# A change to a kernel

A Trainium2 kernel in raw Bass. Each change is traced through the code before it is run; then its result is given, and at the end why.

## The inputs

From the reference program:

~~~python
kernel_name = 'mk_gnn_preln_d2_gnn_r8_9d28d5'
~~~

The reference program's inputs, by name, type and shape:

~~~text
x: float32 [3125, 512]
src: int32 [50000]
dst: int32 [50000]
L0_gnn_Wq: float32 [512, 512]
L0_gnn_bq: float32 [512]
L0_gnn_Wk: float32 [512, 512]
L0_gnn_bk: float32 [512]
L0_gnn_Wo: float32 [512, 512]
L0_gnn_bo: float32 [512]
L1_gnn_W1: float32 [512, 512]
L1_gnn_b1: float32 [512]
L1_gnn_W2: float32 [512, 512]
L1_gnn_b2: float32 [512]
~~~

## The kernel

This version passes the check below. Parts that the changes do not touch are left out, as marked.

~~~python
def build(nc, io):
    import concourse.bass as bass
    from concourse import mybir
    from contextlib import ExitStack
    F32, F32R, BF16, F16, I32 = mybir.dt.float32, mybir.dt.float32r, mybir.dt.bfloat16, mybir.dt.float16, mybir.dt.int32
    ALU, ACT, AX = mybir.AluOpType, mybir.ActivationFunctionType, mybir.AxisListType
    N, D = io["x"].shape
    E = io["src"].shape[0]
    H = 8
    DH = D // H
    WIN = 125
    NW = N // WIN
    EP = 125
    EI = E // EP
    KC = D // 128
    CT = 17
# ... lines 17 to 20 left out
    GTAB = GMAX + 2
# ... lines 22 to 32 left out
    HALF = 1024
    assert N == NW * WIN and E == EP * EI and EI <= COLS and E + CAP <= 128 * COLS and NW % 2 == 1 and N < 2 ** SHIFT
    ctx = ExitStack()
    with ctx:
        def sb(name, shape, dt=F32):
            return ctx.enter_context(nc.sbuf_tensor(name, shape, dt))
        def sem(name):
            return ctx.enter_context(nc.semaphore(name))
# ... lines 41 to 49 left out
        late_rows = sb("late_rows", [128, 2, CT, D], F32R)
# ... lines 51 to 55 left out
        HD, HH = D // 2, H // 2
# ... lines 57 to 66 left out
        with ExitStack() as under_hot:
            node = under_hot.enter_context(nc.sbuf_tensor("node", [128, 4352], F32))
        ohT, near_lists = sb("ohT", [WIN, CAP], F32R), sb("near_lists", [WIN, CAP])
        nrow = node[0:WIN, 0:1024].rearrange("p (b d) -> p b d", b=2)
# ... lines 71 to 77 left out
        with ExitStack() as under_late_oh:
            oh = under_late_oh.enter_context(nc.sbuf_tensor("oh", [128, 2, CT, WIN], F32))
        late_oh = sb("late_oh", [128, 2, CT, WIN], F32R)
# ... lines 81 to 98 left out
        oh_sum = junk[:, 0, 0:2 * WIN].rearrange("p (b n) -> p b n", b=2)
        HEADED = [(1, 2, 0), (3, 4, 1), (7, 2, 2)]
        HEADS = sum(k for _, k, _ in HEADED)
        HEAD_AT = {t: n for n, t in enumerate(t for t0, k, _ in HEADED for t in range(t0, t0 + k))}
# ... lines 103 to 106 left out
        heads = sb("heads", [128, HEADS, D], F32R)
# ... lines 108 to 110 left out
        acc, win_out = (v[:, 0:D] for v in kept_sums)
        kept_den = [v[:, D:D + H] for v in kept_sums]
        bias = (acc, win_out)
# ... lines 114 to 158 left out
        ones = sb("ones", [128, 128])
        iota_i = arena[:, 4 * COLS:4 * COLS + 128].bitcast(I32)
        iota = sb("iota", [128, 128])
# ... lines 162 to 164 left out
        wide = [ctx.enter_context(nc.psum_tensor(f"wide{i}", [128, HALF], F32)) for i in range(2)]
        wide.append(ctx.enter_context(nc.psum_tensor("wide2", [128, HALF], F32)))
        turn = [wide[2][:, i * 512:(i + 1) * 512] for i in range(2)]
        sums = ctx.enter_context(nc.psum_tensor("sums", [128, 1024], F32))
        halves = sums[0:WIN, :].rearrange("p (u c) -> p u c", u=2)[:, :, 0:HD + HH]
        denp, accp = [halves[:, :, 0:HH], halves[:, :, HD:HD + HH]], [halves[:, :, HH:HH + HD], halves[:, :, 0:HD]]
        tiny = sums[:, 512 + HD + HH:1024]
        ends_T = turn[0][0:H, 0:256].rearrange("p (k n) -> p k n", k=2)
# ... lines 173 to 180 stand in the diff
        table_rows = sums[0:1, 0:2 * len(KEPT) * GTAB]
        assert 2 * len(KEPT) * GTAB <= 512
        turned_keys = [sums[:, 0:COLS], sums[:, COLS:2 * COLS]]
        bias_parts = sem("bias_parts")
        XG = 5
        XT = NW // XG
        COUNTED = 5
        NORMS = [(0, 1), (1, 2), (2, XG)]
        ROOTS_AT, NORM_AT = {1: 1, 6: 2}, {3: 1, 8: 2}
        ROW_SPLIT = [(0, 112), (112, WIN)]
        x_in, w_in, bias_in, ends_in = [sem(f"x_in{n}") for n in range(XG)], sem("w_in"), sem("bias_in"), sem("ends_in")
# ... lines 192 to 204 left out
        def node_sems(p, *more):
            return {n: sem(f"{p}_{n}") for n in ("turn_ready", "col_ready", "sum_ready", "out_ready", "out_free", "step", *more)}
        s1, s3, s5 = node_sems("qk", "turn_free", "row_ready", "k_ready"), node_sems("wo", "turn_free", "sum_free", "q_step"), node_sems("fin", "row_free", "sum_free")
        store1 = [sem("store1_0"), sem("store1_1")]
        STORE1 = 2 * 16 * len(ROW_SPLIT)
# ... lines 210 to 215 left out
        load5 = [sem("load5_0"), sem("load5_1")]
# ... lines 217 to 219 left out
        KEY_TURNS = [(238, 1), (251, 0), (271, 0), (286, 0)]
        PARTS = [(0, 3), (3, 4), (7, 5), (12, CT - 12)]
        head_made, tail_made = sem("head_made"), sem("tail_made")
        PART = [max(n for n, (t0, k) in enumerate(PARTS) if t0 <= t) for t in range(CT)]
        def chunk_sems(p):
            s = {n: sem(f"{p}_{n}") for n in ("idx_ready", "decode", "oh_ready", "step",
                                              "acc_ready", "out_free")}
            if p == "ag":
                s["pk_free"], s["acc_free"] = sem("ag_pk_free"), sem("ag_acc_free")
# ... lines 229 to 231 left out
            s["rows_in"] = [[sem(f"{p}_rows_in{b}_{n}") for n in range(len(PARTS))] for b in range(2)]
            s["rows_free"] = [sem(f"{p}_rows_free{n}") for n in range(len(PARTS))]
            last = "store" if p == "at" else "kept"
            s[last] = sem(f"{p}_{last}")
            return s
        at, ag = chunk_sems("at"), chunk_sems("ag")
# ... lines 238 to 250 left out
        MERGE = 3
# ... lines 252 to 259 left out
        STEPS, FLAG_STEPS = 2 * len(Q_GROUPS) + 9, 5
        SEG_STEP, PASSED_STEP, RES_STEP, LINKED_STEP = STEPS - 7, STEPS - 4, STEPS - 1, FLAG_STEPS - 1
        passed = {n: sem(f"{n}_passed") for n in ("sp", "pool", "dve", "pe")}
# ... lines 263 to 277 left out
        def given(eng, condition, body):
            if condition is True:
                body()
            elif condition is not False:
                with eng.If(condition):
                    body()
        def within(g, count):
            return True if isinstance(g, int) and g < NW else g < count
# ... lines 286 to 291 left out
        def chunks(eng, count, body):
            def pair(i):
                for b in range(2):
                    given(eng, within(i * 2 + b, count), lambda: body(i * 2 + b, b, i))
            rounds(eng, count, pair)
        def pipeline(eng, count, full, tail):
            def pair(i):
                for b in range(2):
                    g = i * 2 + b
                    sure = within(g, count)
                    given(eng, sure, lambda: full(g, b, i))
                    if sure is not True:
                        with eng.If(g == count):
                            tail(g, b, i)
            rounds(eng, count + 1, pair)
# ... lines 307 to 313 left out
        def _(sp):
# ... lines 315 to 327 left out
            def stored_qk(t):
                hold(sp, "sp", store1[t % 2], (t // 2 + 1) * STORE1)
                sp.sem_inc(s1["out_free"], 1)
# ... lines 331 to 360 left out
            def load_q(g, b):
                row = sp.value_load(chunk_i[0:1, 0, 1, bass.ds(g + LAG, 1)], min_val=0, max_val=N - WIN)
                hold(sp, "sp", q_free, g + 1)
                for p0, p1 in ROW_SPLIT:
                    sp.dma_start(q_win[p0:p1, b, :, :].bitcast(F32), qtab[bass.ds(row + p0, p1 - p0), :, :]).then_inc(q_in[b], 16)
            def store_window(n, b, made, stored, meanwhile=lambda: None):
                row = sp.value_load(chunk_i[0:1, 0, 1, bass.ds(n, 1)], min_val=0, max_val=N - WIN)
                hold(sp, "sp", merge_step, made * MERGE)
                for p0, p1 in ROW_SPLIT:
                    sp.dma_start(attn_tab[bass.ds(row + p0, p1 - p0), :], kept_sums[b][p0:p1, :]).then_inc(at["store"], 16)
                meanwhile()
                hold(sp, "sp", at["store"], stored * (16 * len(ROW_SPLIT)))
                sp.sem_inc(at["out_free"], 1)
# ... lines 374 to 384 left out
            def attend(g, b, i):
                load_chunk(0, at, g + 2, b)
                load_q(g + 1, 1 - b)
                if isinstance(g, int) and g == BO_AT:
                    sp.dma_start(bo_rows[:, :], io["bo"].partition_broadcast(WIN)).then_inc(bias_in, 16)
                given(sp, g >= LAG, lambda: store_window(g, b, g + 1, g + 1))
# ... lines 391 to 400 left out
            def attend_last(g, b, i):
# ... lines 402 to 407 left out
                for n in range(2):
                    load_chunk(1, ag, n, n)
# ... lines 410 to 414 left out
            sp.sem_inc(at["store"], LAG * 16 * len(ROW_SPLIT))
            pipeline(sp, count, attend, attend_last)
# ... lines 417 to 422 left out
            count1 = chunk_count(sp, 1)
            sp.wait_ge(s3["sum_ready"], NW)
            sp.dma_start(w_sb[:, 0, :, :], io["W2T"].rearrange("(c p) d -> p c d", p=128)).then_inc(w_in, 16)
            def load_rows(n, b):
                row = sp.value_load(chunk_i[0:1, 1, 1, bass.ds(n + LAG, 1)], min_val=0, max_val=N - WIN)
                hold(sp, "sp", s5["row_free"], n + 1)
                for p0, p1 in ROW_SPLIT:
                    sp.dma_start(nrow[p0:p1, b, :], h2tab[bass.ds(row + p0, p1 - p0), :]).then_inc(load5[b], 16)
            def store_out(n, b):
                row = sp.value_load(chunk_i[0:1, 1, 1, bass.ds(n + LAG, 1)], min_val=0, max_val=N - WIN)
                hold(sp, "sp", s5["out_ready"], n + 1)
                for p0, p1 in ROW_SPLIT:
                    sp.dma_start(io["out"][bass.ds(row + p0, p1 - p0), :], nout[p0:p1, b, 0, :]).then_inc(store5, 16)
                hold(sp, "sp", store5, (n + 1) * (16 * len(ROW_SPLIT)))
                sp.sem_inc(s5["out_free"], 1)
            load_chunk(1, ag, 2, 0)
            for b in range(2):
                sp.wait_ge(store4[b], 16 * ((NW + 1 - b) // 2))
            load_rows(0, 0)
# ... lines 442 to 449 stand in the diff
                gp.memset(key[:, j, 0, :], float(PADKEY)).then_inc(pool_step, 1)
            gp.iota(bit_i[:, 0, :], pattern=[[0, 7]], base=0, channel_multiplier=1).then_inc(pool_step, 1)
            gp.iota(bit_i[:, 1, :], pattern=[[1, 7]], base=0, channel_multiplier=0).then_inc(pool_step, 1)
            gp.wait_ge(pool_step, 4)
            gp.sem_inc(consts, 1)
            gp.memset(ident[:, :], 0.0).then_inc(pool_step, 1)
            gp.memset(ones[:, :], 1.0).then_inc(pool_step, 1)
            gp.memset(padkey[:, :], PADKEY).then_inc(pool_step, 1)
            gp.iota(iota_i[:, :], pattern=[[1, 128]], base=0, channel_multiplier=0).then_inc(pool_step, 1)
            gp.iota(limit_i[:, :], pattern=[[CAP, E // CAP + 1]], base=0, channel_multiplier=0).then_inc(pool_step, 1)
# ... lines 460 to 462 left out
            gp.tensor_copy(iota[:, :], iota_i[:, :]).then_inc(pool_step, 1)
            gp.tensor_copy(limit[:, :], limit_i[:, :]).then_inc(pool_step, 1)
            gp.wait_ge(pool_step, 9 + 1 + 2)
            gp.tensor_scalar(minus[:, :], ident[0:WIN, 0:WIN], -1.0, None, ALU.mult).then_inc(pool_step, 1)
            gp.wait_ge(pool_step, 9 + 1 + 2 + 1)
            gp.sem_inc(consts, 1)
            def gather(s, tab, into, g, b, first=0, end=CT):
                if first == 0:
                    hold(gp, "pool", s["idx_ready"], g + 1)
                for t in range(first, end):
                    if t == PARTS[PART[t]][0]:
                        hold(gp, "pool", s["rows_free"][PART[t]], g + 1)
# ... lines 475 to 490 left out
            def compare(t, b):
                hot = gp.tensor_scalar(oh[:, b, t, :], iota[:, 0:WIN], loc[:, b, t + 1:t + 2], None, ALU.is_equal)
# ... lines 493 to 496 left out
            def attend(g, b, i):
                gp.wait_ge(at["decode"], g * 4 + 4)
                hold(gp, "pool", at["acc_ready"], g + 1)
# ... lines 500 to 509 left out
                more = within(g + 1, count)
                given(gp, more, gather_and_compare)
# ... lines 512 to 514 left out
            chunks(gp, count, attend)
            gp.wait_ge(sort_ready, 2)
            count1 = chunk_count(gp, 1)
            SCALED_AHEAD = 4
            def scale_rows(t):
# ... lines 520 to 523 left out
                gp.tensor_tensor(v, v, attn_rows[:, t, D:D + H].unsqueeze(2).to_broadcast([WIN, H, DH]), ALU.mult).then_inc(rows_scaled, 1)
            for t in range(SCALED_AHEAD):
                scale_rows(t)
            def store_h2(t, b, i):
                if t + SCALED_AHEAD < NW:
                    scale_rows(t + SCALED_AHEAD)
                hold(gp, "pool", s3["out_ready"], t + 1)
                gp.dma_start(h2tab[bass.ds(t * WIN, WIN), :], nout[:, b, 0, :]).then_inc(store4[b], 16)
            def stored_h2(t, b, i):
                hold(gp, "pool", store4[b], i * 16 + 16)
                gp.sem_inc(s3["out_free"], 1)
# ... lines 535 to 537 left out
        def _(act):
# ... lines 539 to 545 left out
            def turned(t, b, i, s, ring, n=1):
                act.wait_ge(s["turn_ready"], t + 1)
                act.activation(ncol[:, b, :, :], turn[b][:, 0:KC * WIN].rearrange("p (c n) -> p c n", c=KC), ACT.Copy).then_inc(s["col_ready"], 1)
# ... lines 549 to 568 left out
            def second_part(t):
                act.wait_ge(rest_ready, t + 1)
                act.activation(part_stage[t % STAGES][:, 1, :], wide[t % 2][0:WIN, 0:D], ACT.Copy).then_inc(s1["out_ready"], 1)
# ... lines 572 to 574 left out
            def zero_part(n):
                if n < ZERO_PARTS:
                    size = CT * D // ZERO_PARTS
                    act.activation(last_rows[:, n * size:(n + 1) * size], zero[:, 0:1].to_broadcast([128, size]), ACT.Copy).then_inc(consts, 1)
                elif n == ZERO_PARTS:
                    act.activation(last_oh, zero[:, 0:1].to_broadcast([128, CT * WIN]), ACT.Copy).then_inc(consts, 1)
# ... lines 581 to 585 left out
            for t in range(NW):
# ... lines 587 to 594 left out
                act.wait_ge(s1["out_free"], t + 1)
# ... lines 596 to 598 left out
                act.activation(k_stage[t % STAGES], wide[t % 2][0:WIN, D:2 * D], ACT.Copy)
# ... lines 600 to 603 left out
                act.wait_ge(s1["sum_ready"], t + 1)
                act.activation(part_stage[t % STAGES][:, 0, :], wide[t % 2][0:WIN, 0:D], ACT.Copy).then_inc(part_ready, 1)
            second_part(NW - 1)
            count = chunk_count_after(act, 0)
            def messages(g, b, t0, t1, ready):
                for t in range(t0, t1):
                    for h in range(H):
                        last = act.activation(msgs[:, t, h // HH, h % HH * DH:(h % HH + 1) * DH], rows[:, 1 - b, t, h * DH:(h + 1) * DH],
                                              ACT.Copy, scale=den_in[1 - b][:, t, h // HH, h % HH:h % HH + 1])
                    last.then_inc(ready, 1)
            def scale_sums(g, b):
# ... lines 615 to 618 left out
                act.wait_ge(at["out_free"], g + 1)
                for h in range(H):
                    last = act.activation(kept_sums[1 - b][:, h * DH:(h + 1) * DH], kept_sums[b][:, h * DH:(h + 1) * DH], ACT.Copy, scale=alpha[:, 1 - b, h:h + 1])
                last.then_inc(acc_scaled, 1)
# ... lines 623 to 628 left out
            def one(g, b, i):
# ... lines 630 to 635 left out
                act.sem_inc(at["rows_free"][1], 1)
                messages(g, b, 8, EARLY, act_msg_ready)
                act.wait_ge(at["acc_ready"], g + 1)
                messages(g, b, EARLY, 13, act_msg_ready)
                act.wait_ge(act_msg_ready, g * (CT - MT) + 12 - MT)
                act.sem_inc(at["rows_free"][2], 1)
                messages(g, b, 13, CT, act_msg_ready)
                act.wait_ge(act_msg_ready, (g + 1) * (CT - MT))
                act.sem_inc(at["rows_free"][3], 1)
                scale_sums(g, b)
            def last(g, b, i):
                weights(g, b)
                act.wait_ge(at["acc_ready"], g + 1)
                messages(g, b, TT, CT, act_tail_ready)
                scale_sums(g, b)
            pipeline(act, count, one, last)
            def h2(t, b, i):
# ... lines 653 to 655 left out
                act.wait_ge(s3["out_free"], t + 1)
                act.activation(nout[:, b, 0, :], x_sb[:, bass.ds(t, 1), :].rearrange("p a d -> p (a d)"), ACT.Relu,
                               bias=shift[:, b:b + 1], scale=rstd[:, b:b + 1]).then_inc(s3["out_ready"], 1)
            def h2_turned(t, b, i):
                act.activation(spare[:, :], ones[0:1, 0:1], ACT.Sqrt).then_inc(table_in, 1)
                act.wait_ge(table_in, t + 1)
                turned(t, b, i, s3, 2)
            ahead(act, NW, 2, h2_turned, h2)
            count1 = chunk_count_after(act, 1)
            def fin_turned(k, n, free):
                act.wait_ge(s5["turn_ready"], n)
                act.sem_inc(free, 1)
                act.activation(ncol[:, k, :, :], turn[k][:, 0:KC * WIN].rearrange("p (c n) -> p c n", c=KC), ACT.Copy).then_inc(s5["col_ready"], 1)
            fin_turned(0, 1, s5["row_free"])
            def make_heads(n, g, b, i):
                t0, k, part = HEADED[n]
                act.wait_ge(ag["rows_in"][b][part], (i + 1) * PARTS[part][1] * 16)
                act.wait_ge(ag["rows_free"][part], g + 2)
                act.activation(heads[:, HEAD_AT[t0]:HEAD_AT[t0] + k, :], late_rows[:, b, t0:t0 + k, :].bitcast(F32), ACT.Copy)
                for t in range(t0, t0 + k):
                    m = g * HEADS + HEAD_AT[t]
                    if not isinstance(m, int) or m >= 2:
                        act.wait_ge(tail_made, m - 1)
# ... lines 679 to 703 stand in the diff
            for n in range(len(PARTS)):
                pe.sem_inc(at["rows_free"][n], 1)
                pe.sem_inc(ag["rows_free"][n], 2)
            pe.sem_inc(at["acc_ready"], 1)
            pe.sem_inc(msgs_free, 1)
            pe.sem_inc(hot_tail_ready, 1)
            pe.sem_inc(q_free, 2)
            pe.sem_inc(wide_free, 2)
            pe.wait_ge(consts, 2)
            def totals():
                pe.wait_ge(side_done, 2 * NW)
                pe.matmul(totp, ones[0:EP, :], cnt[:, :, :], start=True, stop=True).then_inc(tot_ready, 1)
            def turn_keys(n):
                for j in range(2):
                    pe.wait_ge(key_step[j], KEY_TURNS[n][0])
                    for c in range(4):
                        last = pe.transpose(turned_keys[j][:, c * 128:(c + 1) * 128], key[:, j, KEY_TURNS[n][1], c * 128:(c + 1) * 128], ident[:, :])
                    last.then_inc(keys_turned[j], 1)
            def turn_tables():
                pe.wait_ge(tot_free, 2)
                for j in range(2):
                    for n, k in enumerate(KEPT):
                        at_col = (j * len(KEPT) + n) * GTAB
                        last = pe.matmul(table_rows[:, at_col:at_col + GTAB], cols[0:GTAB, j, k:k + 1], ident[0:GTAB, 0:GTAB], start=True, stop=True)
                last.then_inc(tot_ready, 1)
# ... lines 729 to 735 left out
            def to_cols(t, b, s, src):
                pe.wait_ge(s["turn_free"], t + 1)
                for c in range(KC):
                    last = pe.transpose(turn[b][:, c * WIN:(c + 1) * WIN], src[:, c * 128:(c + 1) * 128], ident[0:WIN, 0:WIN])
                last.then_inc(s["turn_ready"], 1)
            def product(out, b, w, start=True, stop=True):
                for c in range(KC):
                    last = pe.matmul(out, ncol[:, b, c, :], w_sb[:, w, c, :], start=start and c == 0, stop=stop and c == KC - 1)
                return last
            pe.wait_ge(w_in, 32)
            def qk_cols(t, b, i):
                pe.wait_ge(s1["row_ready"], t + 1)
                to_cols(t, b, s1, nrow[:, b, :])
            def with_bias(t, k):
                out = wide[t % 2][0:WIN, k * D:(k + 1) * D]
                product(out, t % 2, k, stop=False)
                return pe.matmul(out, ones_row[:, 0:WIN], bias_row[:, k, :], start=False, stop=True)
            def leave(t):
                pe.wait_ge(part_ready, t + 1)
                pe.matmul(wide[t % 2][0:WIN, 0:D], minus[:, :], part_stage[t % STAGES][:, 0, :], start=False, stop=True, skip_group_check=True).then_inc(rest_ready, 1)
            pe.wait_ge(bias_parts, 4)
            qk_cols(0, 0, 0)
            for t in range(NW):
# ... lines 759 to 768 left out
                with_bias(t, 0).then_inc(s1["sum_ready"], 1)
# ... lines 770 to 773 left out
            def add_messages(g, b, t, tail=False):
# ... lines 775 to 789 left out
                for u in range(2):
                    last = pe.matmul(halves[:, u, :], oh[:, 1 - b, t, :], rhs[side][:, t, u, :], start=t == 0, stop=t == CT - 1)
                if t == CT - 1:
                    last.then_inc(at["acc_ready"], 1)
                elif t == EARLY - 1 and not tail:
                    last.then_inc(msgs_free, 1)
            def fade_factors(g, b):
                pe.wait_ge(faded_ready, g + 1)
                pe.wait_ge(others_ready, g + 1)
                pe.matmul(alphap, others[0:1, 1 - b, :], ones[0:1, 0:H], start=True, stop=False)
                pe.matmul(alphap, oh[0:1, 1 - b, 0, :], faded[0:1, :], start=False, stop=True).then_inc(alpha_turned, 1)
            def attend(g, b, i):
                pe.wait_ge(flag_step, g * FLAG_STEPS + LINKED_STEP)
                pe.wait_ge(alpha_ready, g + 1)
                for k in range(2):
                    t = (CT - 1, 0)[k]
                    last = pe.transpose(whole_turn[:, k, :], sides_pen[:, b, k, t:t + 1].to_broadcast([128, H]), ident[:, :])
                last.then_inc(whole_turned, 1)
                todo = iter(range(CT))
                pe.wait_ge(ohT_ready, g + 1)
                pe.wait_ge(q_in[b], (i + 1) * 16 * len(ROW_SPLIT))
                for n, (t0, k) in enumerate(Q_GROUPS):
                    pe.wait_ge(wide_free, g * len(Q_GROUPS) + n + 1)
                    for t in range(t0, t0 + k):
                        for part in range(SPLIT):
                            last = pe.matmul(wide[n % 2][:, (t - t0) * D:(t - t0 + 1) * D], ohT[:, :].rearrange("p (e t) -> p t e", t=CT)[:, t, :],
                                             q_win[:, b, part, :], start=part == 0, stop=part == SPLIT - 1)
                    last.then_inc(q_ready, 1)
# ... lines 818 to 834 left out
            def attend_last(g, b, i):
# ... lines 836 to 838 left out
                pe.wait_ge(q_in[b], (i + 1) * 16 * len(ROW_SPLIT))
                hold(pe, "pe", alpha_ready, g + 2)
            pipeline(pe, count, attend, attend_last)
            pe.wait_ge(w_in, 64)
            def wo_cols(t, b, i):
                pe.wait_ge(rows_scaled, t + 1)
                to_cols(t, b, s3, attn_rows[:, t, 0:D])
            def wo(t, b, i):
                pe.wait_ge(s3["col_ready"], t + 1)
                pe.wait_ge(s3["sum_free"], t + 1)
                product(wide[b][0:WIN, 0:D], b, 0).then_inc(s3["sum_ready"], 1)
            wo_cols(0, 0, 0)
            for t in range(NW):
                if t + 1 < NW:
                    wo_cols(t + 1, (t + 1) % 2, (t + 1) // 2)
                wo(t, t % 2, t // 2)
            count1 = chunk_count_after(pe, 1)
            pe.wait_ge(w_in, 80)
            def fin_cols(src, k):
# ... lines 858 to 891 stand in the diff
            def then(ins):
                steps[0] += 1
                ins.then_inc(step, 1)
                dve.wait_ge(step, steps[0])
            def moments(n):
                tiles = range(NORMS[n][0] * XT, NORMS[n][1] * XT)
                for x in range(*NORMS[n]):
                    dve.wait_ge(x_in[x], 16 * len(ROW_SPLIT))
                    for t in range(x * XT, (x + 1) * XT):
                        dve.bn_stats(stats[:, t, :], x_sb[:, t, :]).then_inc(s1["step"], 1)
                dve.wait_ge(s1["step"], tiles.stop)
                for t in tiles:
                    last = dve.bn_aggr(mv[:, t, :], stats[:, t, :])
                then(last)
                group = slice(tiles.start, tiles.stop)
                dve.tensor_scalar(rstd[:, group], mv[:, group, 1], EPS, None, ALU.add).then_inc(var_ready, 1)
            def normed(n):
                group = slice(NORMS[n][0] * XT, NORMS[n][1] * XT)
                dve.wait_ge(std_ready, n + 1)
                then(dve.reciprocal(rstd[:, group], rstd[:, group]))
                dve.scalar_tensor_tensor(shift[:, group], mv[:, group, 0], -1.0, rstd[:, group], ALU.mult, ALU.mult).then_inc(norm_ready, 1)
# ... lines 913 to 917 left out
            dve.tensor_scalar(edge[:, :], iota[:, 0:NW], -float(WIN), 0.5, ALU.mult, ALU.add).then_inc(step, 1)
# ... lines 919 to 923 left out
            for j in range(2):
                dve.scalar_tensor_tensor(key[0:EP, j, 0, 0:EI], endf[:, j, :], float(2 ** SHIFT), endf[:, 1 - j, :], ALU.mult, ALU.add).then_inc(key_step[j], 1)
            moments(0)
            then(dve.tensor_copy(ones_row[:, :], zero[0:BR, 0:1].to_broadcast([BR, 128])))
            for p in (0, BR - 1):
                then(dve.tensor_scalar(ones_row[p:p + 1, :], ones_row[p:p + 1, :].bitcast(F32), 1.0, None, ALU.add))
# ... lines 930 to 932 left out
            then(dve.tensor_copy(lane[:, :], bit_i[:, 0, 0:1]))
            then(dve.tensor_scalar(lane_edge[:, :], lane[:, :], float(CAP), None, ALU.mult))
            then(dve.tensor_tensor(bit_i[:, 0, :], bit_i[:, 0, :], bit_i[:, 1, :], ALU.logical_shift_right))
            then(dve.tensor_scalar(bit_i[:, 0, :], bit_i[:, 0, :], 1, None, ALU.bitwise_and))
            then(dve.tensor_scalar(sign[:, 0:7], bit_i[:, 0, :], -2.0, 1.0, ALU.mult, ALU.add))
            dve.tensor_scalar(sign[:, 7:8], sign[:, 0:1], -1.0, None, ALU.mult).then_inc(step, 1)
            dve.tensor_tensor(turn_sign[:, 0:6], sign[:, 0:6], sign[:, 1:7], ALU.mult).then_inc(step, 1)
# ... lines 940 to 945 left out
            zrow = zero[:, 0:1].to_broadcast([128, NW])
            def find_totals():
                dve.wait_ge(tot_ready, 1)
                then(dve.tensor_scalar(both_start, totp, -0.5, E / 2.0, ALU.mult, ALU.add))
                dve.sem_inc(tot_free, 1)
                dve.tensor_tensor(both_tot[:, :, 0:NW - 1], both_start[:, :, 1:NW], both_start[:, :, 0:NW - 1], ALU.subtract).then_inc(step, 1)
                dve.tensor_scalar(both_tot[:, :, NW - 1:NW], both_start[:, :, NW - 1:NW], -1.0, float(E), ALU.mult, ALU.add).then_inc(step, 1)
                steps[0] += 2
                dve.wait_ge(step, steps[0])
            def chunk_tables():
# ... lines 956 to 958 left out
                then(dve.tensor_tensor(over_limit, flat(both_tot).unsqueeze(2).to_broadcast([128, 2 * NW, LIMITS]),
                                       limit[:, :].unsqueeze(1).to_broadcast([128, 2 * NW, LIMITS]), ALU.is_gt))
                then(dve.tensor_reduce(flat(nch), over_limit, AX.X, ALU.add))
                then(dve.tensor_scalar(flat(nch), flat(nch), 1.0, None, ALU.max))
                for j in range(2):
                    dve.tensor_tensor_scan(cend[:, j, :], zrow, nch[:, j, :], 0.0, ALU.add, ALU.add).then_inc(step, 1)
# ... lines 965 to 967 left out
                then(dve.tensor_tensor(flat(cst), flat(cend), flat(nch), ALU.subtract))
                dve.tensor_scalar(begun, cst, lane[:, :], None, ALU.is_le).then_inc(step, 1)
                dve.scalar_tensor_tensor(flat(base), flat(cst), -float(CAP), flat(both_start), ALU.mult, ALU.add).then_inc(step, 1)
# ... lines 971 to 974 left out
                windows = iota[:, 0:NW].unsqueeze(1).to_broadcast([128, 2, NW])
                then(dve.scalar_tensor_tensor(held, cend, lane[:, :], begun, ALU.is_gt, ALU.mult))
                dve.tensor_tensor(stacked[:, :, FIRST, :], base, held, ALU.mult).then_inc(step, 1)
                dve.scalar_tensor_tensor(stacked[:, :, ROW, :], held, float(WIN), windows, ALU.mult, ALU.mult).then_inc(step, 1)
                dve.tensor_tensor(stacked[:, :, WINDOW, :], held, windows, ALU.mult).then_inc(step, 1)
# ... lines 980 to 982 left out
                dve.tensor_scalar(cols[:, :, FIRST], cols[:, :, FIRST], lane_edge[:, :], float(E), ALU.add, ALU.min).then_inc(step, 1)
                for j, (scale, plus) in enumerate(((1.0, -1.0), (-1.0, 1.0))):
                    dve.tensor_scalar(cols[:, j, FLAG:FLAG + 1], cols[:, j, FLAG:FLAG + 1], scale, plus, ALU.mult, ALU.add).then_inc(step, 1)
# ... lines 986 to 1051 left out
            class Steps:
                def __init__(self, s, g, k):
                    self.s, self.first, self.k, self.n = s, g * k, k, 0
                def mark(self, ins):
                    self.n += 1
                    ins.then_inc(self.s, 1)
                    return self.n
                def seen(self, n):
                    dve.wait_ge(self.s, self.first + n)
                def then(self, ins):
                    self.seen(self.mark(ins))
# ... lines 1063 to 1099 left out
            then(dve.tensor_scalar(key[:, 0, 0, :].bitcast(I32), key[:, 0, 1, :].bitcast(I32), SHIFT, None, ALU.logical_shift_right))
            dve.wait_ge(sorted_keys[1], 1)
            dve.tensor_scalar(key[:, 1, 0, 0:COLS // 2].bitcast(F16), key[:, 0, 0, :].bitcast(I32), -float(MID), None, ALU.add).then_inc(sorted_nodes, 1)
# ... lines 1103 to 1108 left out
            def decode(s, g, b, i, loads=2, ops=3, whole_decode=True):
# ... lines 1110 to 1115 left out
                dve.tensor_copy(first_chunk[:, b, :], par[:, b, 1:2]).then_inc(s["decode"], 1)
                if ops > 3:
                    dve.tensor_scalar(node_id[:, b:b + 1], lane[0:WIN, :], par[0:WIN, b, 0:1], -float(MID), ALU.add, ALU.add).then_inc(s["decode"], 1)
                dve.wait_ge(s["decode"], g * ops + ops - 1)
                dve.tensor_scalar(loc[:, b, lo:hi], keyi[:, lo:hi], par[:, b, 0:1], None, ALU.subtract).then_inc(s["decode"], 1)
                dve.wait_ge(s["decode"], g * ops + ops)
                dve.wait_ge(s["idx_ready"], g + 1)
                if ops == 3:
                    dve.sem_inc(s["pk_free"], 1)
            def node_hot(g, b):
                dve.tensor_scalar(ohT[:, :], near[:, b, :], node_id[:, b:b + 1], None, ALU.is_equal).then_inc(ohT_ready, 1)
            def late_hot(g, b):
                dve.tensor_tensor(late_oh[:, b, :, :], late_iota.unsqueeze(1).to_broadcast([128, CT, WIN]),
                                  loc[:, b, 1:CT + 1].unsqueeze(2).to_broadcast([128, CT, WIN]), ALU.is_equal).then_inc(ag["oh_ready"], 1)
            def flags(g, b, scanned=lambda: None):
                st = Steps(flag_step, g, FLAG_STEPS)
                here = loc[:, b, 1:CT + 1]
                st.mark(dve.tensor_tensor(same[:, b, :], loc[:, b, 1:CT + 2], loc[:, b, 0:CT + 1], ALU.is_equal))
                st.mark(dve.tensor_tensor(sides_pen[:, b, :, :], here.unsqueeze(1).to_broadcast([128, 2, CT]),
                                          here[:, ::CT - 1].unsqueeze(2).to_broadcast([128, 2, CT]), ALU.is_equal))
                st.seen(2)
                st.then(dve.tensor_tensor(sides_pen[:, b, :, :], sides_pen[:, b, :, :], same[:, b, ::CT].unsqueeze(2).to_broadcast([128, 2, CT]), ALU.mult))
                st.then(dve.tensor_scalar(linked[:, b, :], linked[:, b, :], 1.0, BIG, ALU.subtract, ALU.mult))
                assert st.n == LINKED_STEP
                scanned()
                st.then(dve.tensor_copy(pen[:, 0:SEGS].rearrange("p (h t) -> p h t", h=H)[:, :, 1:CT], same[:, b, 1:CT].unsqueeze(1).to_broadcast([128, H, CT - 1])))
                st.end()
# ... lines 1143 to 1160 left out
            def messages(g, b, groups, ready):
                dve.wait_ge(exp_ready, g + 1)
                for t0, k in groups:
                    for u in range(2):
                        weights = den_in[1 - b][:, t0:t0 + k, u, :].unsqueeze(3).to_broadcast([128, k, HH, DH])
                        out, k_rows = (v.rearrange("p t (h d) -> p t h d", h=HH) for v in (msgs[:, t0:t0 + k, u, :], rows[:, 1 - b, t0:t0 + k, u * HD:(u + 1) * HD]))
                        last = dve.tensor_tensor(out, k_rows, weights, ALU.mult)
                    last.then_inc(ready, 1)
            def in_halves(v):
                return v.rearrange("p (u c) -> p u c", u=2)
            def merge(r, b):
                st = Steps(merge_step, r, MERGE)
                dve.wait_ge(alpha_ready, r + 1)
                dve.wait_ge(acc_scaled, r + 1)
                st.then(dve.tensor_tensor(kept_den[b], kept_den[1 - b], alpha[:, b, :], ALU.mult))
                dve.wait_ge(at["acc_ready"], r + 1)
                st.mark(dve.tensor_tensor(in_halves(kept_den[b]), in_halves(kept_den[b]), denp[b], ALU.add))
                st.mark(dve.tensor_tensor(in_halves(kept_sums[b][:, 0:D]), in_halves(kept_sums[b][:, 0:D]), accp[b], ALU.add))
                st.end()
            def merge_former(g, b, i):
                if b == 0:
                    given(dve, i > 0, lambda: merge(g, 0))
                else:
                    merge(g, 1)
            def attend(g, b, i):
                st = Steps(at["step"], g + 1, STEPS)
                node_hot(g, b)
                seam = isinstance(g, int) and g == 0
# ... lines 1189 to 1197 left out
                for n in range(len(Q_GROUPS) + 1):
                    if n < len(Q_GROUPS):
                        t0, k = Q_GROUPS[n]
                        dve.wait_ge(q_ready, g * len(Q_GROUPS) + n + 1)
                        for part, (first, tiles) in enumerate(PARTS):
                            if t0 <= first < t0 + k:
                                dve.wait_ge(at["rows_in"][b][part], (i + 1) * tiles * 16)
                        if n >= 3:
                            st.seen(summed[n - 3])
                        made.append(st.mark(dve.tensor_tensor(prod[:, n % 3, 0:k * D], wide[n % 2][:, 0:k * D],
                                                              rows[:, b, t0:t0 + k, :].rearrange("p t d -> p (t d)"), ALU.mult)))
                    if seam and n == SEAM_DECODE:
                        decode(at, g + 1, 1 - b, i + b, 5, 4, False)
                    if n == 1:
                        dve.wait_ge(msg_ready, g + 1)
                        dve.sem_inc(at["rows_free"][0], 1)
                    if n > 0:
                        t0, k = Q_GROUPS[n - 1]
                        st.seen(made[n - 1])
                        dve.sem_inc(wide_free, 1)
                        summed.append(st.mark(dve.tensor_reduce(sc[:, :, t0:t0 + k].rearrange("p h t -> p t h"),
                                                                prod[:, (n - 1) % 3, 0:k * D].rearrange("p (t h d) -> p t h d", t=k, h=H), AX.X, ALU.add)))
                st.seen(summed[-1])
                def line(v):
                    return v.rearrange("p h t -> p (h t)")
                st.then(dve.tensor_tensor_scan(line(seg_max), pen[:, 0:SEGS], line(sc), -BIG, ALU.add, ALU.max))
                seg_made = st.mark(dve.tensor_tensor_scan(line(over)[:, ::-1], pen[:, 1:SEGS + 1][:, ::-1], line(seg_max)[:, ::-1], -BIG, ALU.add, ALU.max))
                assert seg_made == SEG_STEP
                flags(g + 1, 1 - b, lambda: st.seen(seg_made))
                st.mark(dve.tensor_copy(from_left[:, b, 0:1], from_left[:, 1 - b, 128:129]))
                dve.wait_ge(whole_kept, g + 1)
                dve.wait_ge(ends_turned, g + 1)
                st.mark(dve.tensor_tensor_scan(from_left[:, b, 1:129], whole_T[:, 0, :], ends_T[:, 0, :], from_left[:, 1 - b, 128:129], ALU.add, ALU.max))
                st.mark(dve.tensor_tensor_scan(from_right[:, 0:128][:, ::-1], whole_T[:, 1, :][:, ::-1], ends_T[:, 1, :][:, ::-1], -BIG, ALU.add, ALU.max))
                assert st.n == PASSED_STEP
                dve.wait_ge(first_hot, g + 1)
                dve.scalar_tensor_tensor(others[0:1, b, :], oh[0:1, b, 0, :], 1.0, first_chunk[0:1, b, :].to_broadcast([1, WIN]),
                                         ALU.subtract, ALU.mult).then_inc(others_ready, 1)
                hot_tail(b)
                dve.wait_ge(carry_turned, g + 1)
                st.then(dve.tensor_tensor(carried, carry.unsqueeze(3).to_broadcast([128, 2, H, CT]),
                                          sides_pen[:, b, :, :].unsqueeze(2).to_broadcast([128, 2, H, CT]), ALU.add))
                st.then(dve.tensor_reduce(top, reached, AX.X, ALU.max))
                res_made = st.mark(dve.tensor_tensor(res[:, :, :], sc[:, :, :], top, ALU.subtract))
                assert res_made == RES_STEP
                dve.wait_ge(faded_ready, g + 1)
                st.mark(dve.tensor_tensor(fade[:, :], carried[0:1, 0, :, 0], top[0:1, :, 0], ALU.subtract))
                st.end()
            def hot_tail(b):
                t0, k = CT - HOT_TAIL, HOT_TAIL
                dve.tensor_tensor(oh[:, b, t0:CT, :], iota[:, 0:WIN].unsqueeze(1).to_broadcast([128, k, WIN]),
                                  loc[:, b, t0 + 1:CT + 1].unsqueeze(2).to_broadcast([128, k, WIN]), ALU.is_equal).then_inc(hot_tail_ready, 1)
            def attend_last(g, b, i):
                merge_former(g, b, i)
                dve.wait_ge(at["acc_ready"], g + 1)
                messages(g, b, [(t, 4) for t in range(0, TT, 4)], tail_ready)
                dve.wait_ge(at["oh_ready"], g + 1)
                for n in range(2):
                    decode(ag, n, n, 0)
# ... lines 1257 to 1265 left out
            pipeline(dve, count, attend, attend_last)
            count1 = chunk_count(dve, 1)
            def sum_hot(g, b):
                dve.wait_ge(ag["oh_ready"], g + 1)
                dve.tensor_reduce(oh_sum[:, b, :], late_oh[:, b, :, :].bitcast(F32).rearrange("p t n -> p n t"), AX.X, ALU.add).then_inc(ag["kept"], 1)
# ... lines 1271 to 1273 left out
            def with_bias(t, b):
# ... lines 1275 to 1278 left out
                dve.tensor_tensor(xt, xt, bo_rows[:, :], ALU.add).then_inc(s3["q_step"], 1)
            def wo_stats(t, b):
                xt = x_sb[:, t, :]
                dve.wait_ge(s3["q_step"], t + 1)
                dve.wait_ge(s3["sum_ready"], t + 1)
                dve.tensor_tensor(xt, wide[b][0:WIN, 0:D], xt, ALU.add).then_inc(s3["step"], 1)
                hold(dve, "dve", s3["step"], t * 4 + 1)
                dve.sem_inc(s3["sum_free"], 1)
                dve.bn_stats(stats[:, b, :], xt).then_inc(s3["step"], 1)
                hold(dve, "dve", s3["step"], t * 4 + 2)
                dve.bn_aggr(mv[:, b, :], stats[:, b, :]).then_inc(s3["step"], 1)
                dve.wait_ge(s3["step"], t * 4 + 3)
                dve.wait_ge(s3["out_free"], t + 1)
                dve.tensor_scalar(rstd[:, b:b + 1], mv[:, b, 1:2], EPS, None, ALU.add).then_inc(s3["step"], 1)
                dve.wait_ge(s3["step"], t * 4 + 4)
                dve.sem_inc(var_ready, 1)
            def wo_norm(t, b):
                dve.wait_ge(std_ready, len(NORMS) + t + 1)
                dve.reciprocal(rstd[:, b:b + 1], rstd[:, b:b + 1]).then_inc(h2_rstd, 1)
                dve.wait_ge(h2_rstd, t + 1)
                dve.scalar_tensor_tensor(shift[:, b:b + 1], mv[:, b, 0:1], -1.0, rstd[:, b:b + 1], ALU.mult, ALU.mult).then_inc(h2_shift, 1)
            def wo(t, b, i):
                with_bias(t, b)
                wo_stats(t, b)
                wo_norm(t, b)
                if t in DENS_AT:
                    window_dens(DENS_AT[t])
            pairs(dve, NW, wo)
            then(dve.tensor_copy(late_iota, iota[:, 0:WIN]))
            for b in range(2):
                late_hot(b, b)
                sum_hot(b, b)
            then(dve.memset(acc[:, :], 0.0))
            then(dve.memset(den[:, 0:1], 0.0))
            dve.wait_ge(ends_in, 64)
            then(dve.tensor_tensor(last_bias[0], last_bias[0], last_bias[1], ALU.add))
            def make_tails(n, g, b):
                t0, k, _ = HEADED[n]
                for t in range(t0, t0 + k):
                    dve.wait_ge(head_made, g * HEADS + HEAD_AT[t] + 1)
                    dve.tensor_tensor(late_rows[:, b, t, :], copied[HEAD_AT[t] % 2], heads[:, HEAD_AT[t], :].bitcast(F32), ALU.subtract).then_inc(tail_made, 1)
            for n in range(len(HEADED)):
                make_tails(n, 0, 0)
            def agg(g, b, i):
                st = Steps(ag["step"], g, 5)
                keep = first_chunk[0:WIN, b, :]
                def next_ids():
                    dve.wait_ge(ag["rows_in"][b][len(PARTS) - 1], (i + 1) * PARTS[-1][1] * 16)
# ... lines 1327 to 1333 stand in the diff
                st.then(dve.reciprocal(rden[:, 0:1], rden[:, 0:1]))
                dve.wait_ge(ag["out_free"], g + 1)
                st.then(dve.tensor_scalar(win_out[:, :], acc[:, :], rden[:, 0:1], None, ALU.mult))
                dve.sem_inc(ag["out_ready"], 1)
                st.end()
                def next_hot():
                    decode(ag, g + 2, b, i + 1, whole_decode=False)
                    dve.wait_ge(ag["decode"], g * 3 + 9)
                    late_hot(g + 2, b)
                given(dve, within(g + 1, count1), lambda: make_tails(0, g + 1, 1 - b))
# ... lines 1344 to 1351 stand in the diff
                dve.wait_ge(s5["out_free"], g + 1)
# ... lines 1353 to 1360 stand in the diff
    import concourse.bacc as bacc
    from concourse import mybir
    from concourse.bass_utils import run_bass_kernel_spmd
    nc = bacc.Bacc("TRN2", target_bir_lowering=False, num_devices=1, dynamic_dma_scratch_size=8192)
    by_head = np.arange(np.asarray(x).shape[1]).reshape(-1, 8).T.reshape(-1)
    arrays = {
        "x": x, "src": src, "dst": dst, "Wq": np.asarray(L0_gnn_Wq)[:, by_head], "bq": np.asarray(L0_gnn_bq)[by_head],
        "Wk": np.asarray(L0_gnn_Wk)[:, by_head], "bk": np.asarray(L0_gnn_bk)[by_head],
        "Wo": np.asarray(L0_gnn_Wo)[by_head, :], "bo": L0_gnn_bo, "W1T": np.asarray(L1_gnn_W1).T, "b1": L1_gnn_b1,
# ... lines 1370 to 1377 left out
~~~

## The check

Each version is built for the chip and then run in the instruction-level simulator with its race detector on. The run must end, and the outputs must be finite and agree with the reference within bounds. A version can fail by a data race, a semaphore race, a deadlock, NaN or inf, wrong values, a read of memory that it has not written, or a refusal by the build. The simulator fills memory that was never written with NaN and refuses most reads of bytes that still belong to an earlier tile.

## Change 1, to the kernel above

~~~diff
--- before.py
+++ after.py
@@ -173,8 +173,9 @@
         carry = turn[0][:, 256:256 + 2 * H].rearrange("p (k h) -> p k h", k=2)
         whole_turn = turn[1][0:H, 0:256].rearrange("p (k n) -> p k n", k=2)
         alphap = turn[1][0:WIN, 256:256 + H]
-        aggp = sums[0:WIN, 0:D]
+        aggp = [sums[0:WIN, 0:D], wide[1][0:WIN, 0:D]]
         degp = turn[1][0:WIN, KC * WIN:KC * WIN + 1]
+        finp = wide[0][0:WIN, 0:D]
         copied = [wide[k][:, D:2 * D] for k in range(2)]
         late_iota = sums[:, 512:512 + WIN]
         totp = tiny[:, 0:2 * NW].rearrange("p (j w) -> p j w", j=2)
@@ -442,8 +443,8 @@
             def aggregate(g, b, i):
                 load_rows(g + 1, 1 - b)
                 given(sp, within(g + 3, count1), lambda: load_chunk(1, ag, g + 3, 1 - b))
-                store_out(g, b)
-            chunks(sp, count1, aggregate)
+                given(sp, not isinstance(g, int) or g > 0, lambda: store_out(g - 1, 1 - b))
+            pipeline(sp, count1, aggregate, lambda g, b, i: store_out(g - 1, 1 - b))
         @block.gpsimd
         def _(gp):
             for j in range(2):
@@ -679,25 +680,27 @@
                     act.activation(copied[HEAD_AT[t] % 2], late_rows[:, b, t, :].bitcast(F32), ACT.Copy).then_inc(head_made, 1)
             for n in range(len(HEADED)):
                 make_heads(n, 0, 0, 0)
+            def both_turned(g):
+                fin_turned(1, g * 2 + 2, ag["out_free"])
+                fin_turned(0, g * 2 + 3, s5["row_free"])
             def fin(g, b, i):
                 given(act, within(g + 1, count1), lambda: make_heads(0, g + 1, 1 - b, i + b))
-                fin_turned(1, g * 2 + 2, ag["out_free"])
-                fin_turned(0, g * 2 + 3, s5["row_free"])
+                given(act, not isinstance(g, int) or g > 0, lambda: both_turned(g - 1))
                 for n in range(1, len(HEADED)):
                     given(act, within(g + 1, count1), lambda: make_heads(n, g + 1, 1 - b, i + b))
-            chunks(act, count1, fin)
+            pipeline(act, count1, fin, lambda g, b, i: both_turned(g - 1))
         @block.tensor
         def _(pe):
             pe.sem_inc(s5["row_free"], 2)
-            for s in (s3, s5):
-                pe.sem_inc(s["sum_free"], 2)
+            pe.sem_inc(s3["sum_free"], 2)
+            pe.sem_inc(s5["sum_free"], 1)
             for s in (s1, s3):
                 pe.sem_inc(s["turn_free"], 2)
             for s in (s1, s3, s5):
                 pe.sem_inc(s["out_free"], 2)
             pe.sem_inc(s1["out_free"], STAGES - 2)
             pe.sem_inc(ag["pk_free"], 2)
-            pe.sem_inc(ag["acc_free"], 1)
+            pe.sem_inc(ag["acc_free"], 2)
             for s in (at, ag):
                 pe.sem_inc(s["out_free"], 1)
             pe.sem_inc(at["out_free"], LAG)
@@ -858,34 +861,39 @@
                 for c in range(KC):
                     last = pe.transpose(turn[k][:, c * WIN:(c + 1) * WIN], src[:, c * 128:(c + 1) * 128], ident[0:WIN, 0:WIN])
                 last.then_inc(s5["turn_ready"], 1)
+            pe.wait_ge(s3["sum_free"], NW + 2)
             pe.wait_ge(load5[0], 16 * len(ROW_SPLIT))
             fin_cols(nrow[:, 0, :], 0)
             def agg(g, b, i):
                 pe.wait_ge(ag["kept"], g + 1)
                 pe.wait_ge(ag["acc_free"], g + 1)
-                pe.matmul(degp, oh_sum[:, b, :], ones[:, 0:1], start=True, stop=True)
                 for n, (t0, k) in enumerate(PARTS):
                     pe.wait_ge(ag["rows_in"][b][n], (i + 1) * k * 16)
                     for t in range(t0, t0 + k):
                         if t in HEAD_AT:
                             pe.wait_ge(tail_made, g * HEADS + HEAD_AT[t] + 1)
-                            pe.matmul(aggp, late_oh[:, b, t, :], heads[:, HEAD_AT[t], :], start=False, stop=False)
-                            last = pe.matmul(aggp, late_oh[:, b, t, :], late_rows[:, b, t, :], start=False, stop=False)
+                            pe.matmul(aggp[b], late_oh[:, b, t, :], heads[:, HEAD_AT[t], :], start=False, stop=False)
+                            last = pe.matmul(aggp[b], late_oh[:, b, t, :], late_rows[:, b, t, :], start=False, stop=False)
                         else:
-                            last = pe.matmul(aggp, late_oh[:, b, t, :].bitcast(F32), late_rows[:, b, t, :].bitcast(F32), start=t == 0, stop=t == CT - 1)
-                    last.then_inc(ag["acc_ready"] if n == len(PARTS) - 1 else ag["rows_free"][n], 1)
+                            last = pe.matmul(aggp[b], late_oh[:, b, t, :].bitcast(F32), late_rows[:, b, t, :].bitcast(F32), start=t == 0, stop=t == CT - 1)
+                    if n < len(PARTS) - 1:
+                        last.then_inc(ag["rows_free"][n], 1)
+                pe.wait_ge(ag["acc_free"], g + 2)
+                pe.matmul(degp, oh_sum[:, b, :], ones[:, 0:1], start=True, stop=True).then_inc(ag["acc_ready"], 1)
+                pe.wait_ge(ag["acc_ready"], g + 1)
+                pe.sem_inc(ag["rows_free"][len(PARTS) - 1], 1)
+                given(pe, not isinstance(g, int) or g > 0, lambda: fin(g - 1, b, i))
+            def fin(g, next_b, next_i):
                 pe.wait_ge(s5["sum_free"], g + 1)
                 pe.wait_ge(s5["col_ready"], g * 2 + 1)
-                product(wide[b][0:WIN, 0:D], 0, 1, stop=False)
-                pe.wait_ge(ag["acc_ready"], g + 1)
-                pe.sem_inc(ag["rows_free"][len(PARTS) - 1], 1)
+                product(finp, 0, 1, stop=False)
                 pe.wait_ge(ag["out_ready"], g + 1)
                 fin_cols(win_out, 1)
-                pe.wait_ge(load5[1 - b], (i + b + 1) * 16 * len(ROW_SPLIT))
-                fin_cols(nrow[:, 1 - b, :], 0)
+                pe.wait_ge(load5[next_b], (next_i + 1) * 16 * len(ROW_SPLIT))
+                fin_cols(nrow[:, next_b, :], 0)
                 pe.wait_ge(s5["col_ready"], g * 2 + 2)
-                product(wide[b][0:WIN, 0:D], 1, 0, start=False).then_inc(s5["sum_ready"], 1)
-            chunks(pe, count1, agg)
+                product(finp, 1, 0, start=False).then_inc(s5["sum_ready"], 1)
+            pipeline(pe, count1, agg, lambda g, b, i: fin(g - 1, b, i))
         @block.vector
         def _(dve):
             steps = [0]
@@ -1327,7 +1335,7 @@
                     row_ids(ag, b, i + 1)
                 given(dve, within(g + 2, count1), next_ids)
                 dve.wait_ge(ag["acc_ready"], g + 1)
-                st.mark(dve.scalar_tensor_tensor(acc[:, :], acc[:, :], keep, aggp, ALU.mult, ALU.add))
+                st.mark(dve.scalar_tensor_tensor(acc[:, :], acc[:, :], keep, aggp[b], ALU.mult, ALU.add))
                 st.then(dve.scalar_tensor_tensor(den[:, 0:1], den[:, 0:1], keep, degp, ALU.mult, ALU.add))
                 dve.sem_inc(ag["acc_free"], 1)
                 st.then(dve.tensor_scalar(rden[:, 0:1], den[:, 0:1], 1.0, None, ALU.max))
@@ -1344,8 +1352,11 @@
                 given(dve, within(g + 2, count1), next_hot)
                 for n in range(1, len(HEADED)):
                     given(dve, within(g + 1, count1), lambda: make_tails(n, g + 1, 1 - b))
+                given(dve, not isinstance(g, int) or g > 0, lambda: rows_out(g - 1, 1 - b))
+                given(dve, within(g + 2, count1), lambda: sum_hot(g + 2, b))
+            def rows_out(g, b):
                 w = dve.value_load(chunk_i[0:1, 1, 3, bass.ds(g + LAG, 1)], min_val=0, max_val=NW - 1)
-                out = wide[b][0:WIN, 0:D]
+                out = finp
                 dve.wait_ge(s5["sum_ready"], g + 1)
                 dve.tensor_tensor(out, out, last_bias[0], ALU.add).then_inc(s5["step"], 1)
                 dve.wait_ge(s5["step"], g + 1)
@@ -1353,8 +1364,7 @@
                 dve.tensor_tensor(nout[:, b, 0, :], out, x_sb[:, bass.ds(w, 1), :].rearrange("p a d -> p (a d)"), ALU.add).then_inc(s5["out_ready"], 1)
                 dve.wait_ge(s5["out_ready"], g + 1)
                 dve.sem_inc(s5["sum_free"], 1)
-                given(dve, within(g + 2, count1), lambda: sum_hot(g + 2, b))
-            chunks(dve, count1, agg)
+            pipeline(dve, count1, agg, lambda g, b, i: rows_out(g - 1, 1 - b))
 def kernel(x, src, dst, L0_gnn_Wq, L0_gnn_bq, L0_gnn_Wk, L0_gnn_bk, L0_gnn_Wo, L0_gnn_bo,
            L1_gnn_W1, L1_gnn_b1, L1_gnn_W2, L1_gnn_b2):
     import numpy as np
~~~

### Trace

1. The diff, hunk by hunk.
- PSUM: `aggp` becomes a pair, `sums[0:WIN, 0:D]` and `wide[1][0:WIN, 0:D]`; new `finp = wide[0][0:WIN, 0:D]`.
- SP: `store_out` lags one chunk; `chunks` becomes `pipeline` with a tail.
- ACT: both `fin_turned` calls lag one chunk as `both_turned(g - 1)`.
- PE seeds: `s5["sum_free"]` 2 to 1, `ag["acc_free"]` 1 to 2.
- PE: new wait `s3["sum_free"] >= NW + 2`; `degp` matmul moves behind the parts and carries `acc_ready`; `fin` split off and lagged.
- DVE: reads `aggp[b]`; `rows_out` split off, lagged, on `finp`.

2. Banks. `nrow` takes 1024 columns as two rows, so D = 512, one fp32 bank, and KC = 4. `aggp[0]` is bank 0 of `sums`, `aggp[1]` bank 0 of `wide[1]`, `finp` bank 0 of `wide[0]`; `copied` holds bank 1 of `wide[0]` and `wide[1]`. `degp` is column 500 of `turn[1]`, the same bank into which `fin_cols(win_out, 1)` transposes columns 0 to 499. No new space is taken.

3. `aggp[b]` reuse. PE `agg(g)` waits `acc_free >= g + 1`; with seed 2 this means DVE has finished merging chunk g - 2, the last reader of `aggp[b]`: g = 2 needs 3, one DVE increment, which follows `st.then` on the `den` update of chunk 0. The group starts at t = 0, not in `HEAD_AT`, with `start=t == 0`. The last s3 readers of `wide[0]` and `wide[1]` in `wo_stats` are covered by `pe.wait_ge(s3["sum_free"], NW + 2)`, seed 2 plus NW increments.

4. `degp` against DVE. `pe.wait_ge(ag["acc_free"], g + 2)` holds the write until DVE has read `degp` of chunk g - 1: g = 0 needs 2 (seed), g = 1 needs 3. The Trainium skill, TensorE: Matmul & The Clock Gate, states that matmuls complete in program order, so `acc_ready` on the `degp` matmul also covers the `aggp[b]` group.

5. Bank `turn[1]`, DVE read against PE transposes. DVE reads `degp(g)` after `acc_ready >= g + 1`. In the same PE trip, right after `acc_ready`, `fin(g - 1, b, i)` runs with its own g one lower. For trip 1: `fin(0)` waits `sum_free >= 1` (seed), `col_ready >= 1`, and `ag["out_ready"] >= 1`, which DVE raised in `agg(0)`, before its trip 1. Then `fin_cols(win_out, 1)` writes bank `turn[1]`. Meanwhile DVE `agg(1)` passes `acc_ready >= 2` and issues the `den` update that reads `degp` in that bank. Does anything keep the two apart? Before the change the transposes waited on `out_ready >= g + 1` of the same chunk, which followed the `degp` read. Now they wait only on chunk g - 1. DVE's read waits only on `acc_ready`, which precedes the transposes. No printed wait orders them in either direction. The partitions are 0 to 124 for `degp` and 0 to 127 for the transposes, the same quadrants. The Trainium skill, PSUM — Partial Sum Buffer, states that two engines on one bank and quadrant collide even at disjoint columns. This is an unordered pair from trip 1 on, on every schedule. Both start from the same `acc_ready` event: PE first runs four matmuls of `product`, DVE first runs the 512-wide `acc` update, so they are also close in time.

6. Bank `turn[1]`, ACT read against the `degp` write. ACT `fin_turned(1, 2)` reads `turn[1]` for chunk 0 and raises `col_ready` to 2. PE `fin(0)` waits `col_ready >= 2` before its last product, and `degp(2)` comes later on PE; that order holds. ACT's read against DVE's `degp(1)` read is a second pair: ACT waits only `turn_ready >= 2`, raised by the transposes of step 5, which do not follow the DVE read. Two readers on one bank, unordered as well.

7. `win_out`. DVE `agg(1)` waits `ag["out_free"] >= 2` before overwriting; ACT raises it in `fin_turned(1, 2, ...)` after `turn_ready >= 2`, i.e. after the transposes read `win_out` of chunk 0. Closed by that wait.

8. `finp`. `fin(g)` waits `sum_free >= g + 1`: g = 0 by seed, g = 1 by DVE `rows_out(0)`, raised after `out_ready >= 1` on its last read. DVE's `rows_out(g)` waits `sum_ready >= g + 1`, carried by the final product. One buffer, one credit; the count agrees.

9. `ncol` and `turn[0]`. `fin(0)`: product reads `ncol[:, 0]` after `col_ready >= 1`; `fin_cols(nrow[:, next_b], 0)` writes `turn[0]` after that same wait covers ACT's earlier read. ACT rewrites `ncol[:, 0]` after `turn_ready >= 3`, behind the product in PE order. `load5`: trip 1 has b = 1, i = 0, wait `load5[1] >= 32`, met by `load_rows(1, 1)`; trip 2 has b = 0, i = 1, wait `load5[0] >= 64`. These match the former `(i + b + 1)` counts.

10. Cycle check, trip 1. ACT: `make_heads(0, 2, ...)` waits `rows_free[0] >= 4`, raised by PE `agg(1)` part 0, which needs tails of chunk 1 from DVE `agg(0)`, which needs ACT trip 0; that completes, with DVE `out_free >= 1` from the seed. Inside it, m = 16, 17 wait `tail_made >= 15, 16`: m = 16 needs 15, below 16 tails already made for chunks 0 and 1; m = 17 needs 16, also met. So ACT reaches `both_turned(0)` without DVE trip 1, `out_free` reaches 2, and DVE goes on to `make_tails(0, 2)`. `rows_in` for chunk 2 follows `load_chunk(1, ag, 2, 0)` and `next_ids` in DVE trip 0. No cycle shows in the printed lines; the bodies of `load_chunk` and `rounds` are left out.

11. SP. Trip g: `load_rows(g + 1)` waits `row_free >= g + 2`; seed 2 plus ACT's first increment gives 3, enough for trips 0 and 1; trip 2 needs 4, from `both_turned(0)`, which needs only `load_rows(1)`. `store_out(g - 1, 1 - b)` reads `nout[:, 1 - b]`, the slot `rows_out(g - 1, 1 - b)` wrote. The tails at g = count1 run `fin`, `both_turned`, `rows_out` and `store_out` for chunk count1 - 1; `fin` needs `load_rows(count1)`, issued in SP trip count1 - 1. Totals agree.

12. Weighing. Counts, tails and address-level orders close at steps 3, 4, 7, 8, 9 and 11, and no deadlock appears. The fault that remains is bank `turn[1]`: the DVE read of `degp` for chunk 1 is unordered against PE's `fin_cols(win_out, 1)` for chunk 0, with ACT's read as a second pair. The columns are disjoint, so only a check by bank reports it. The forecast is a data race in the form of a PSUM bank conflict, first at trip 1 of the aggregation loop.

Verdict before the run: it fails with a data race (chance of passing: 27 in 100).

### Result

The version failed with a data race.

~~~text
PsumBankConflict: PSUM bank conflict (core 0): PE WRITE(wide2) and the earlier DVE READ(wide2) both use PSUM bank 5, partitions 0-31, and nothing orders them: the earlier instruction is DVE instruction #2092 and engine PE is only synchronized with DVE instructions through #2088.
Prior Instruction I-27194 : DVE TensorScalarPtr out=[dt.float32@den_set:[[8, 125], [1, 1]]] in=[dt.float32@den_set:[[8, 125], [1, 1]], dt.float32@first_chunk_set+1:[[2, 125], [1, 1]], dt.float32@wide2_set+1012:[[1024, 125], [1, 1]]] op0=AluOpType.mult reverse0=False op1=AluOpType.add reverse1=False apply_transpose=False is_tensor_scalar_addr=False is_scalar_tensor_tensor=True is_tensor_tensor_scan=False negate_second_output=False  update:S[ag_step]++1
Current Instruction I-20043 :  PE Matmult wait:S[ag_out_ready]>=1 out=[dt.float32@wide2_set+512:[[1024, 128], [1, 125]]] in=[dt.float32@ident_set:[[128, 125], [1, 125]], dt.float32@kept_sums1_set:[[520, 125], [1, 128]]] start_tensor_calc=True stop_tensor_calc=True is_transpose=True tile_size=(128, 128) tile_position=(0, 0) 
~~~

## Trying a fix

Step 5 found this: wide2+1012 is `degp`, column 500 of `turn[1]`, read by DVE. The PE transpose into wide2+512, waiting ag_out_ready>=1, is `fin_cols(win_out, 1)` of chunk 0 in trip 1. Both lie in bank 5. Lagging `fin` lost the order; PE needs the current chunk's `acc_free`.

~~~diff
--- before.py
+++ after.py
@@ -883,10 +883,11 @@
                 pe.wait_ge(ag["acc_ready"], g + 1)
                 pe.sem_inc(ag["rows_free"][len(PARTS) - 1], 1)
-                given(pe, not isinstance(g, int) or g > 0, lambda: fin(g - 1, b, i))
-            def fin(g, next_b, next_i):
+                given(pe, not isinstance(g, int) or g > 0, lambda: fin(g - 1, b, i, g + 3))
+            def fin(g, next_b, next_i, deg_read):
                 pe.wait_ge(s5["sum_free"], g + 1)
                 pe.wait_ge(s5["col_ready"], g * 2 + 1)
                 product(finp, 0, 1, stop=False)
                 pe.wait_ge(ag["out_ready"], g + 1)
+                pe.wait_ge(ag["acc_free"], deg_read)
                 fin_cols(win_out, 1)
                 pe.wait_ge(load5[next_b], (next_i + 1) * 16 * len(ROW_SPLIT))
@@ -894,5 +895,5 @@
                 pe.wait_ge(s5["col_ready"], g * 2 + 2)
                 product(finp, 1, 0, start=False).then_inc(s5["sum_ready"], 1)
-            pipeline(pe, count1, agg, lambda g, b, i: fin(g - 1, b, i))
+            pipeline(pe, count1, agg, lambda g, b, i: fin(g - 1, b, i, g + 2))
         @block.vector
         def _(dve):
~~~

In trip g, `acc_free` reaches seed 2 plus g + 1 once DVE has read `degp` of chunk g; the tail asks for the final total, count1 + 2. DVE raises it before waiting on `out_free`, so no cycle forms. ACT's read then follows DVE's read through `turn_ready`, and the next `degp` write follows ACT through `col_ready`. Another hidden conflict or a fault in left-out lines remains the risk, but a pass is likely. Chance of passing: 84 in 100.

The patched version passed the check.

The run confirms that the added `acc_free` wait orders the bank's accesses in the simulator (not run on a chip). It cures the fault, but from trip 1 on PE starts the next chunk's `aggp` group only after DVE has read the current chunk's sums, so the pair no longer lets that group run ahead. Product 0 of `fin` stays before the wait. In the tail the wait is redundant: `out_ready` implies it.

## Why change 1 failed

The rule comes from the Trainium skill, PSUM — Partial Sum Buffer: two engines that access one bank and quadrant at the same time collide, even at disjoint columns.

In the original kernel `fin_cols(win_out, 1)` followed `out_ready >= g + 1` of the same chunk, which DVE raised after its `degp` read.

By that page, a chip would raise `PSUM_COLLISION` and could read a wrong degree whenever the two accesses overlap in time (not run).

The trace in hindsight. The forecast was right. Step 5 decided it, with the pair, bank and trip that the message shows.

Step 5's "DVE's read waits only on `acc_ready`" omits the earlier `rows_in` wait in `next_ids`; that wait does not follow the transposes, so the finding stands.

Step 11's "needs only `load_rows(1)`" is false: `both_turned(0)` also needs `ag["out_ready"] >= 1` and, through `make_heads(0, 2, ...)`, `load_chunk(1, ag, 2, 0)`.

Steps 10 and 11 rested on left-out bodies (`load_chunk`, `gather`, `rounds`). The patched version keeps every wait of the failing version and adds one on PE, and its run ended, which settles the deadlock doubt for the simulator. Step 6's second pair follows from the same code, but the message does not report it; the patch orders it too, as ACT's read follows the transposes that now wait.

To carry over. When a change lags one stage of a loop by a chunk, list every PSUM view that stage touches by bank and quadrant rather than by column, including small ones tucked behind a larger view. For each other engine using that bank and quadrant, check that some wait still orders its access in the current chunk against the lagged stage, in one direction or the other.
